# A change to a kernel

A Trainium2 kernel in raw Bass. Each change is traced through the code before it is run; then its result is given, and at the end why.

## The inputs

From the reference program:

~~~python
kernel_name = 'mk_xattn_ffn_d1_seqx_r4_0668e9'
~~~

The reference program's inputs, by name, type and shape:

~~~text
x: float32 [2, 1024, 256]
ctx_768: float32 [2, 77, 192]
L0_xattn_Wq: float32 [256, 512]
L0_xattn_Wk: float32 [192, 512]
L0_xattn_Wv: float32 [192, 512]
L0_xattn_Wo: float32 [512, 256]
L0_xattn_bo: float32 [256]
L0_ffn_w_gate: float32 [1024, 256]
L0_ffn_w_up: float32 [1024, 256]
L0_ffn_w_down: float32 [256, 1024]
~~~

## The kernel

This version passes the check below. Parts that the changes do not touch are left out, as marked.

~~~python
from contextlib import ExitStack
import concourse.bass as bass
from concourse import mybir
F32 = mybir.dt.float32
F32R = mybir.dt.float32r
F16 = mybir.dt.float16
BF16 = mybir.dt.bfloat16
ALU = mybir.AluOpType
ACT = mybir.ActivationFunctionType
AX_X = mybir.AxisListType.X
P = 128
B, S, D = 2, 1024, 256
CTX, DC = 77, 192
H, DH = 8, 64
INNER = H * DH
FF = 1024
PER_BATCH = S // P
TILES = B * PER_BATCH
KD = D // P
KC = 2
PC = DC // KC
HC = INNER // P
ROWS = H * CTX
HALF = ROWS // 2
PT = 5
PAD = PT * P
KF = FF // P
HF = FF // 2
LN_EPS = 1e-5
Q_EPS = 1e-5
SCALE = DH ** -0.5
QMAX = 127.0
F16_ZERO = 1536.0
MAGIC = float(2 ** 23 + 0x6600)
ROUND = float(3 * 2 ** 22)
XG = 4
NG = TILES // XG
WCH = 6
WC = 1024
WARM_UP = 9
def build(nc, x, ctx_t, wq_t, wk, wv, wo, bo, wg_t, wu_t, wd_t, out):
    with ExitStack() as stack:
        def sb(name, shape, dt=F32):
            return stack.enter_context(nc.sbuf_tensor(name, shape, dt))
        def sem(name):
            return stack.enter_context(nc.semaphore(name))
        x_sb = sb("x_sb", [P, TILES, D])
        xc_sb = sb("xc_sb", [P, TILES, D])
        ctx_sb = sb("ctx_sb", [PC, KC, B * CTX])
        wq_sb = sb("wq_sb", [P, HC, D])
        wk_sb = sb("wk_sb", [PC, KC, INNER])
        wv_sb = sb("wv_sb", [PC, KC, INNER])
        wo_sb = sb("wo_sb", [P, HC, D])
        bo_sb = sb("bo_sb", [1, D])
        w_sb = sb("w_sb", [P, WCH, WC])
        w_q = sb("w_q", [P, WCH, WC], BF16)
        ident = sb("ident", [P, P])
        ident16 = sb("ident16", [P, P], F16)
        ones = sb("ones", [P, P])
        bias_row = sb("bias_row", [1, P])
        minus_half = sb("minus_half", [P, TILES])
        kv_t = sb("kv_t", [P, HC, B * CTX])
        v_diag = sb("v_diag", [P, B, HC, 2 * P])
        a_hi = sb("a_hi", [P, B, KD, ROWS], F32R)
        a_lo = sb("a_lo", [P, B, KD, ROWS], F32R)
        bw_hi = sb("bw_hi", [P, B, PT, D], F32R)
        bw_lo = sb("bw_lo", [P, B, PT, D], F32R)
        xn_sb = sb("xn_sb", [P, 2, D])
        xt_hi = sb("xt_hi", [P, 2, KD, P], F32R)
        xt_lo = sb("xt_lo", [P, 2, KD, P], F32R)
        expd = sb("expd", [P, 2, ROWS])
# ... lines 72 to 89 left out
        w_gain = sb("w_gain", [P, 1])
        w_tmp = sb("w_tmp", [P, 2])
        x_amax = sb("x_amax", [P, TILES])
        x_step = sb("x_step", [P, TILES])
        x_inv = sb("x_inv", [P, TILES])
        x_mul = sb("x_mul", [P, TILES])
        x_step2 = sb("x_step2", [P, TILES])
        h_unit = sb("h_unit", [P, TILES])
        x_rounded = sb("x_rounded", [P, 2, D])
        xq_t = sb("xq_t", [P, 2, KD, P], BF16)
        g_relu = sb("g_relu", [P, 2, HF])
        g_sq = sb("g_sq", [P, 2, HF])
        h_sb = sb("h_sb", [P, 2, FF])
        h_least = sb("h_least", [P, TILES])
        h_unit_down = sb("h_unit_down", [P, TILES])
        h_amax = sb("h_amax", [P, 2])
        h_step = sb("h_step", [P, 2])
        h_mul = sb("h_mul", [P, 2])
        y_unit = sb("y_unit", [P, TILES])
        h_rounded = sb("h_rounded", [P, 2, FF])
        hq_t = sb("hq_t", [P, 2, KF, P], BF16)
        bank = [stack.enter_context(nc.psum_tensor(f"bank{n}", [P, 512], F32)) for n in range(8)]
        xt_ps = bank[6][:, 0:KD * P].rearrange("p (k q) -> p k q", k=KD)
        pt_ps = (bank[4][:, 0:3 * P], bank[5][:, 0:2 * P])
        PT_CUT = (slice(0, 3), slice(3, PT))
        ht_ps = [bank[4 + u][:, :].bitcast(F16) for u in range(2)]
        xq_ps = bank[6][:, 0:P].bitcast(F16)
        x_in = [sem(f"x_in{g}") for g in range(NG)]
        kq_in, vo_in, w_in = sem("kq_in"), sem("vo_in"), [sem(f"w_in{n}") for n in range(3)]
        ident_set, consts_set = sem("ident_set"), sem("consts_set")
        k_done, k_copied = sem("k_done"), sem("k_copied")
        v_done, v_copied, v_zeroed = sem("v_done"), sem("v_copied"), sem("v_zeroed")
        a_done, a_hi_done, a_lo_done = sem("a_done"), sem("a_hi_done"), sem("a_lo_done")
        bw_done, bw_hi_done, bw_lo_done = sem("bw_done"), sem("bw_hi_done"), sem("bw_lo_done")
        stats_done, mv_done, ve_done = sem("stats_done"), sem("mv_done"), sem("ve_done")
        rstd_done, xn_done = sem("rstd_done"), sem("xn_done")
        w_abs_done, w_sum_done, w_scaled = sem("w_abs_done"), sem("w_sum_done"), sem("w_scaled")
        w_consts = sem("w_consts")
        w_rounded, w_clipped, w_quantised = sem("w_rounded"), sem("w_clipped"), sem("w_quantised")
        pool_waited, dve_waited = sem("pool_waited"), sem("dve_waited")
        xt_done, xt_hi_done, xt_lo_done = sem("xt_done"), sem("xt_hi_done"), sem("xt_lo_done")
        scores_done, max_done, exp_done = sem("scores_done"), sem("max_done"), sem("exp_done")
        inv_done, probs_done = sem("inv_done"), sem("probs_done")
        pt_done, pt_hi_done, pt_lo_done = sem("pt_done"), sem("pt_hi_done"), sem("pt_lo_done")
        attn_done, x1_done = sem("attn_done"), sem("x1_done")
        stats2_done, ve2_done = sem("stats2_done"), sem("ve2_done")
        agg2_done, rstd2_done = sem("agg2_done"), sem("rstd2_done")
        xc_done, xamax_done = sem("xc_done"), sem("xamax_done")
        xcoef, least_done = sem("xcoef"), sem("least_done")
        xr_done, xqt_done, xqt_copied = sem("xr_done"), sem("xqt_done"), sem("xqt_copied")
        gate_up_done = sem("gate_up_done")
        relu_done, square_done, h_done = sem("relu_done"), sem("square_done"), sem("h_done")
        hamax_done, hstep_done, hmul_done = sem("hamax_done"), sem("hstep_done"), sem("hmul_done")
        yunit_done = sem("yunit_done")
        hr_done, ht_done, ht_copied = sem("hr_done"), sem("ht_done"), sem("ht_copied")
        down_done, y_done, stored = sem("down_done"), sem("y_done"), sem("stored")
        block = stack.enter_context(nc.Block())
        x_view = x.rearrange("b (p i) d -> p i b d", p=P)
        out_view = out.rearrange("b (p i) d -> p i b d", p=P)
        IG = XG // B
        def a_place(g):
            c, n = divmod(g, 4)
            first = n % 2 + 4 * (n // 2)
            return c, bank[g], slice(first, first + 3, 2)
        AG = 4 * KD
        def v_place(c):
            return bank[4 + c // 2][:, (c % 2) * B * CTX:(c % 2 + 1) * B * CTX]
        BW_GROUPS = [(b, kt, min(2, PT - kt), bank[(7, 4, 5)[kt // 2]]) for b in range(B) for kt in range(0, PT, 2)]
        BG = len(BW_GROUPS) // B
        def after(t, n):
            return not isinstance(t, int) or t >= n
        def inside(t):
            return not isinstance(t, int) or 0 <= t < TILES
        @block.sync
        def _(sp):
            def load_x(g):
                for b in range(B):
                    sp.dma_start(x_sb[:, g * XG + b:(g + 1) * XG:B, :],
                                 x_view[:, g * IG:(g + 1) * IG, b, :]).then_inc(x_in[g], 16)
            sp.dma_start(wk_sb[:, :, :], wk.rearrange("(c p) n -> p c n", p=PC)).then_inc(kq_in, 16)
            sp.dma_start(wq_sb[:, :, :], wq_t.rearrange("(c p) n -> p c n", p=P)).then_inc(kq_in, 16)
            load_x(0)
            load_x(1)
            for n, w in enumerate((wg_t, wu_t, wd_t)):
                sp.dma_start(w_sb[:, 2 * n:2 * n + 2, :].rearrange("p c n -> p (c n)").rearrange(
                    "p (k m) -> p k m", m=w.shape[1]), w.rearrange("(k p) m -> p k m", p=P)).then_inc(w_in[n], 16)
            load_x(2)
            load_x(3)
            with sp.Fori(0, PER_BATCH) as i:
                sp.wait_ge(y_done, i * B + B)
                for b in range(B):
                    sp.dma_start(out_view[:, bass.ds(i, 1), b, :],
                                 x_sb[:, bass.ds(i * B + b, 1), :]).then_inc(stored, 16)
            sp.wait_ge(stored, 16 * TILES)
        @block.gpsimd
        def _(pool):
            pool.memset(ident[:, :], 0.0).then_inc(ident_set, 1)
            pool.memset(ident16[:, :], 0.0).then_inc(ident_set, 1)
            pool.wait_ge(ident_set, 2)
            for m in (ident, ident16):
                pool.affine_select(out=m[:, :], in_=m[:, :], compare_op=ALU.not_equal, fill=1.0, base=0,
                                   pattern=[[-1, P]], channel_multiplier=1).then_inc(ident_set, 1)
            pool.memset(minus_half[:, :], -0.5).then_inc(consts_set, 1)
            pool.memset(probs[:, :, ROWS:PAD], 0.0).then_inc(consts_set, 1)
            pool.memset(bias_row[:, :], 0.0).then_inc(consts_set, 1)
            pool.memset(ones[:, :], 1.0).then_inc(consts_set, 1)
            pool.memset(v_diag[:, :, :, :], 0.0).then_inc(v_zeroed, 1)
            pool.wait_ge(consts_set, 4)
            pool.memset(probs[:, :, ROWS:ROWS + 1], 1.0).then_inc(consts_set, 1)
            pool.memset(bias_row[:, ROWS % P:ROWS % P + 1], 1.0).then_inc(consts_set, 1)
            def invert_std(g):
                tiles = slice(g * XG, (g + 1) * XG)
                pool.wait_ge(ve_done, g + 1)
                pool.tensor_tensor(rstd[:, tiles], var_eps[:, tiles], minus_half[:, tiles],
                                   ALU.pow).then_inc(rstd_done, 1)
            def normalise(t, u):
                pool.wait_ge(inv_done, t + 1)
                if after(t, 2):
                    pool.wait_ge(pt_done, 2 * t - 2)
                pool.tensor_tensor(probs[:, u, 0:ROWS].rearrange("p (h j) -> p h j", h=H),
                                   expd[:, u, :].rearrange("p (h j) -> p h j", h=H),
                                   inv_sum[:, u, :].unsqueeze(2).to_broadcast([P, H, CTX]),
                                   ALU.mult).then_inc(probs_done, 1)
            def centre(t, u):
                one = bass.ds(t, 1)
                pool.wait_ge(agg2_done, t + 1)
                pool.sem_inc(pool_waited, 1)
                pool.tensor_tensor(xc_sb[:, one, :], x_sb[:, one, :],
                                   mv2[:, u, 0:1].unsqueeze(1).to_broadcast([P, 1, D]),
                                   ALU.subtract).then_inc(xc_done, 1)
            def invert_std2(half):
                tiles = slice(half * PER_BATCH, (half + 1) * PER_BATCH)
                pool.wait_ge(ve2_done, (half + 1) * PER_BATCH)
                pool.tensor_tensor(rstd2[:, tiles], var_eps2[:, tiles], minus_half[:, tiles],
                                   ALU.pow).then_inc(rstd2_done, 1)
            for g in range(2):
                invert_std(g)
            normalise(0, 0)
            for g in range(2, NG):
                invert_std(g)
            normalise(1, 1)
            with pool.Fori(1, PER_BATCH - 1) as pair:
                t = 2 * pair
                for u in range(2):
                    normalise(t + u, u)
                    centre(t + u - 2, u)
            invert_std2(0)
            for t in range(TILES - 2, TILES + 2):
                if t < TILES:
                    normalise(t, t % 2)
                centre(t - 2, t % 2)
            invert_std2(1)
            def round_h(t, u):
                pool.wait_ge(hmul_done, t + 1)
                if after(t, 2):
                    pool.wait_ge(ht_done, t - 1)
                pool.sem_inc(pool_waited, 1)
                pool.tensor_scalar(h_rounded[:, u, :], h_sb[:, u, :], h_mul[:, u:u + 1], MAGIC, ALU.mult,
                                   ALU.add).then_inc(hr_done, 1)
            round_h(0, 0)
            round_h(1, 1)
            with pool.Fori(1, PER_BATCH) as pair:
                round_h(2 * pair, 0)
                round_h(2 * pair + 1, 1)
        @block.scalar
        def _(act):
            act.dma_start(ctx_sb[:, :, :], ctx_t.rearrange("(c p) n -> p c n", p=PC)).then_inc(kq_in, 16)
            act.dma_start(wv_sb[:, :, :], wv.rearrange("(c p) n -> p c n", p=PC)).then_inc(vo_in, 16)
            act.dma_start(wo_sb[:, :, :], wo.rearrange("(c p) n -> p c n", p=P)).then_inc(vo_in, 16)
            act.dma_start(bo_sb[:, :], bo.rearrange("(a n) -> a n", a=1)).then_inc(vo_in, 16)
            def split_xt(t, u):
                act.wait_ge(xt_done, t + 1)
                act.activation(xt_hi[:, u, :, :], xt_ps, ACT.Copy).then_inc(xt_hi_done, 1)
            def split_pt(t):
                for n in range(2):
                    act.wait_ge(pt_done, 2 * t + n + 1)
                    act.activation(pt_hi[:, PT_CUT[n], :], pt_ps[n].rearrange("p (k q) -> p k q", q=P),
                                   ACT.Copy).then_inc(pt_hi_done, 1)
            def exps(t, u, part):
                if part == 0:
                    act.wait_ge(max_done, t + 1)
                    if after(t, 2):
                        act.wait_ge(probs_done, t - 1)
                for h in range(part * H // 2, (part + 1) * H // 2):
                    ps = bank[2 * u + h // (H // 2)]
                    col = (h % (H // 2)) * CTX
                    last = act.activation(expd[:, u, h * CTX:(h + 1) * CTX], ps[:, col:col + CTX], ACT.Exp,
                                          bias=neg_max[:, u, h:h + 1], accum_out=exp_sum[:, u, h:h + 1])
                if part == 1:
                    last.then_inc(exp_done, 1)
            def split_bw(b):
                for n in range(b * BG, (b + 1) * BG):
                    _, kt, count, ps = BW_GROUPS[n]
                    act.wait_ge(bw_done, n + 1)
                    act.activation(bw_hi[:, b, kt:kt + count, :],
                                   ps[:, 0:count * D].rearrange("p (k d) -> p k d", k=count),
                                   ACT.Copy).then_inc(bw_hi_done, 1)
            def sum_w(n):
                act.wait_ge(w_in[n], 16)
                if n:
                    act.wait_ge(w_abs_done, n)
                act.activation(w_abs[:, :], w_sb[:, 2 * n:2 * n + 2, :].rearrange("p c n -> p (c n)"),
                               ACT.Abs, accum_out=w_sum[:, n:n + 1]).then_inc(w_abs_done, 1)
            def round_w(n):
                act.activation(w_sb[:, bass.ds(n, 1), :], w_sb[:, bass.ds(n, 1), :], ACT.Identity,
                               bias=w_tmp[:, 1:2], scale=w_scale[:, bass.ds(n, 1)]).then_inc(w_rounded, 1)
            def step(t, u):
                split_pt(t)
                if inside(t + 2):
                    exps(t + 2, u, 0)
                if inside(t + 4):
                    split_xt(t + 4, u)
                if inside(t + 2):
                    exps(t + 2, u, 1)
            act.wait_ge(k_done, 1)
            act.activation(kv_t[:, 0:3, :], bank[6][:, 0:3 * B * CTX].rearrange("p (c n) -> p c n", c=3),
                           ACT.Copy).then_inc(k_copied, 1)
            act.activation(kv_t[:, 3, :], bank[7][:, 0:B * CTX], ACT.Copy).then_inc(k_copied, 1)
            for g in range(AG):
                c, ps, heads = a_place(g)
                act.wait_ge(a_done, g + 1)
                act.activation(a_hi[:, :, c, :].rearrange("p b (h j) -> p h b j", h=H)[:, heads],
                               ps[:, 0:2 * B * CTX].rearrange("p (h b j) -> p h b j", h=2, b=B),
                               ACT.Copy, scale=SCALE).then_inc(a_hi_done, 1)
            split_xt(0, 0)
            act.wait_ge(v_done, 1)
            act.wait_ge(v_zeroed, 1)
            for c in range(2):
                for e in range(2):
                    col = (2 * CTX - P) * c + e * CTX
                    act.activation(v_diag[e * DH:(e + 1) * DH, :, c, col:col + CTX],
                                   v_place(c)[e * DH:(e + 1) * DH, :].rearrange("p (b j) -> p b j", b=B),
                                   ACT.Copy).then_inc(v_copied, 1)
            split_xt(1, 1)
            sum_w(0)
# ... lines 325 to 342 left out
            def gate_relu(t, f):
                act.wait_ge(gate_up_done, 2 * t + f + 1)
                if after(t, 1):
                    act.wait_ge(square_done, 2 * t + f - 1)
                act.activation(g_relu[:, f, :], bank[2 * f][:, :], ACT.Relu).then_inc(relu_done, 1)
            def gate_square(t, f):
                act.wait_ge(relu_done, 2 * t + f + 1)
                if after(t, 1):
                    act.wait_ge(h_done, 2 * t + f - 1)
                act.activation(g_sq[:, f, :], g_relu[:, f, :], ACT.Square).then_inc(square_done, 1)
            def copy_ht(t, u):
                act.wait_ge(ht_done, t + 1)
                if after(t, 2):
                    act.wait_ge(down_done, t - 1)
                act.activation(hq_t[:, u, :, :].rearrange("p k q -> p (k q)"), ht_ps[u], ACT.Copy,
                               bias=-F16_ZERO).then_inc(ht_copied, 1)
            def copy_xqt(t, u):
                act.wait_ge(xqt_done, t + 1)
                if after(t, 2):
                    act.wait_ge(gate_up_done, 2 * t - 2)
                act.activation(xq_t[:, u, :, :].rearrange("p k q -> p (k q)"), xq_ps, ACT.Copy,
                               bias=-F16_ZERO).then_inc(xqt_copied, 1)
            def ff_step(t, u):
                if inside(t + 2):
                    gate_relu(t + 2, 0)
                if inside(t + 2):
                    gate_square(t + 2, 0)
                if inside(t + 3):
                    copy_xqt(t + 3, 1 - u)
                if inside(t + 2):
                    gate_relu(t + 2, 1)
                if inside(t + 2):
                    gate_square(t + 2, 1)
                if inside(t):
                    copy_ht(t, u)
# ... lines 378 to 389 left out
        def _(dve):
            def ln_stats(g):
                dve.wait_ge(x_in[g], 16 * B)
                for t in range(g * XG, (g + 1) * XG):
                    dve.bn_stats(stats[:, t, :], x_sb[:, t, :]).then_inc(stats_done, 1)
                for t in range(g * XG, (g + 1) * XG):
                    dve.wait_ge(stats_done, t + 1)
                    dve.bn_aggr(mv[:, t, :], stats[:, t, :]).then_inc(mv_done, 1)
                dve.wait_ge(mv_done, (g + 1) * XG)
                dve.tensor_scalar(var_eps[:, g * XG:(g + 1) * XG], mv[:, g * XG:(g + 1) * XG, 1], LN_EPS, None,
                                  ALU.add).then_inc(ve_done, 1)
            def normalise_x(t, u):
                one = bass.ds(t, 1)
                if after(t, 2):
                    dve.wait_ge(xt_done, t - 1)
                dve.tensor_scalar(xn_sb[:, u, :].unsqueeze(1), x_sb[:, one, :],
                                  mv[:, one, 0:1].rearrange("p a b -> p (a b)"), rstd[:, one],
                                  ALU.subtract, ALU.mult).then_inc(xn_done, 1)
            def split_xt(t, u):
                dve.wait_ge(xt_hi_done, t + 1)
                dve.tensor_tensor(xt_lo[:, u, :, :], xt_ps, xt_hi[:, u, :, :].bitcast(F32),
                                  ALU.subtract).then_inc(xt_lo_done, 1)
            def score_max(t, u):
                dve.wait_ge(scores_done, t + 1)
                if after(t, 2):
                    dve.wait_ge(exp_done, t - 1)
                for n in range(2):
                    last = dve.tensor_reduce(neg_max[:, u, n * H // 2:(n + 1) * H // 2],
                                             bank[2 * u + n][:, 0:HALF].rearrange("p (h j) -> p h j", j=CTX),
                                             AX_X, ALU.max, negate=True)
                last.then_inc(max_done, 1)
            def invert(t, u):
                dve.wait_ge(exp_done, t + 1)
                dve.reciprocal(inv_sum[:, u, :], exp_sum[:, u, :]).then_inc(inv_done, 1)
            def split_pt(t):
                for n in range(2):
                    dve.wait_ge(pt_hi_done, 2 * t + n + 1)
                    dve.tensor_tensor(pt_lo[:, PT_CUT[n], :], pt_ps[n].rearrange("p (k q) -> p k q", q=P),
                                      pt_hi[:, PT_CUT[n], :].bitcast(F32), ALU.subtract).then_inc(pt_lo_done, 1)
            def split_bw(b):
                for n in range(b * BG, (b + 1) * BG):
                    _, kt, count, ps = BW_GROUPS[n]
                    dve.wait_ge(bw_hi_done, n + 1)
                    dve.tensor_tensor(bw_lo[:, b, kt:kt + count, :].rearrange("p k d -> p (k d)"), ps[:, 0:count * D],
                                      bw_hi[:, b, kt:kt + count, :].rearrange("p k d -> p (k d)").bitcast(F32),
                                      ALU.subtract).then_inc(bw_lo_done, 1)
            def residual(t, u):
                one = bass.ds(t, 1)
                dve.wait_ge(attn_done, t + 1)
                dve.tensor_tensor(x_sb[:, one, :], x_sb[:, one, :], bank[7][:, 0:D].unsqueeze(1),
                                  ALU.add).then_inc(x1_done, 1)
            def residual_stats(t, u):
                dve.wait_ge(x1_done, t + 1)
                dve.sem_inc(dve_waited, 1)
                dve.bn_stats(stats2[:, u, :].unsqueeze(1), x_sb[:, bass.ds(t, 1), :]).then_inc(stats2_done, 1)
            def aggregate(t, u):
                dve.wait_ge(stats2_done, t + 1)
                if after(t, 2):
                    dve.wait_ge(xc_done, t - 1)
                dve.sem_inc(dve_waited, 1)
                dve.bn_aggr(mv2[:, u, :], stats2[:, u, :]).then_inc(agg2_done, 1)
            def add_eps(t, u):
                dve.wait_ge(agg2_done, t + 1)
                dve.tensor_scalar(var_eps2[:, bass.ds(t, 1)], mv2[:, u, 1:2], LN_EPS, None,
                                  ALU.add).then_inc(ve2_done, 1)
            def magnitude(t):
                one = bass.ds(t, 1)
                dve.wait_ge(xc_done, t + 1)
                dve.tensor_reduce(x_amax[:, one], xc_sb[:, one, :], AX_X, ALU.max,
                                  apply_absolute_value=True).then_inc(xamax_done, 1)
            def clip_w(n):
                one = bass.ds(n, 1)
                dve.wait_ge(w_rounded, n + 1)
                dve.tensor_scalar(w_q[:, one, :], w_sb[:, one, :], ROUND, 1.0, ALU.subtract,
                                  ALU.min).then_inc(w_clipped, 1)
            def clip_w_below(n):
                one = bass.ds(n, 1)
                dve.wait_ge(w_clipped, n + 1)
                dve.tensor_scalar(w_q[:, one, :], w_q[:, one, :], -1.0, None, ALU.max).then_inc(w_quantised, 1)
            def step(t, u):
                if inside(t + 1):
                    invert(t + 1, 1 - u)
                if after(t, 1):
                    residual(t - 1, 1 - u)
                if inside(t + 4):
                    normalise_x(t + 4, u)
                if inside(t):
                    split_pt(t)
                if after(t, 1):
                    residual_stats(t - 1, 1 - u)
                if after(t, 2):
                    magnitude(t - 2)
                if after(t, 1):
                    aggregate(t - 1, 1 - u)
                if inside(t) and inside(t + 3):
                    score_max(t + 3, 1 - u)
                if inside(t + 4):
                    split_xt(t + 4, u)
                if not inside(t):
                    score_max(t + 3, 1 - u)
                if after(t, 1):
                    add_eps(t - 1, 1 - u)
            def quantiser_x(half):
                tiles = slice(half * PER_BATCH, (half + 1) * PER_BATCH)
                base = 8 * half
                dve.wait_ge(xamax_done, (half + 1) * PER_BATCH)
                dve.wait_ge(rstd2_done, half + 1)
                dve.tensor_tensor(x_step[:, tiles], x_amax[:, tiles], rstd2[:, tiles], ALU.mult).then_inc(xcoef, 1)
                dve.wait_ge(xcoef, base + 1)
                dve.tensor_scalar(x_step[:, tiles], x_step[:, tiles], Q_EPS, None, ALU.max).then_inc(xcoef, 1)
                dve.wait_ge(xcoef, base + 2)
                dve.reciprocal(x_inv[:, tiles], x_step[:, tiles]).then_inc(xcoef, 1)
                dve.tensor_tensor(x_step2[:, tiles], x_step[:, tiles], x_step[:, tiles], ALU.mult).then_inc(xcoef, 1)
                dve.wait_ge(xcoef, base + 4)
                dve.scalar_tensor_tensor(x_mul[:, tiles], x_inv[:, tiles], QMAX, rstd2[:, tiles], ALU.mult,
                                         ALU.mult).then_inc(xcoef, 1)
                dve.scalar_tensor_tensor(h_unit[:, tiles], x_step2[:, tiles], w_gain[:, 0:1], x_step[:, tiles],
                                         ALU.mult, ALU.mult).then_inc(xcoef, 1)
                dve.wait_ge(xcoef, base + 6)
                dve.reciprocal(x_inv[:, tiles], h_unit[:, tiles]).then_inc(xcoef, 1)
                dve.tensor_scalar(h_unit_down[:, tiles], h_unit[:, tiles], w_mean[:, 2:3], None,
                                  ALU.mult).then_inc(xcoef, 1)
                dve.wait_ge(xcoef, base + 8)
                dve.tensor_scalar(h_least[:, tiles], x_inv[:, tiles], Q_EPS, None, ALU.mult).then_inc(least_done, 1)
                dve.wait_ge(least_done, half + 1)
            ln_stats(0)
            dve.wait_ge(rstd_done, 1)
            normalise_x(0, 0)
            normalise_x(1, 1)
            for g in range(AG):
# ... lines 520 to 522 left out
                for b in range(B):
                    last = dve.scalar_tensor_tensor(
                        lo[:, b], ps[:, 0:2 * B * CTX].rearrange("p (h b j) -> p b h j", h=2, b=B)[:, b],
                        SCALE, hi[:, b].bitcast(F32), ALU.mult, ALU.subtract)
                last.then_inc(a_lo_done, 1)
            split_xt(0, 0)
            dve.wait_ge(v_done, 1)
# ... lines 530 to 551 left out
            dve.tensor_scalar(w_mean[:, 0:3], bank[6][:, 0:3], 1.0 / (FF * D), Q_EPS, ALU.mult,
                              ALU.max).then_inc(w_consts, 1)
            dve.memset(w_tmp[:, 1:2], ROUND).then_inc(w_consts, 1)
            dve.wait_ge(w_consts, 2)
            dve.reciprocal(w_scale[:, 0:WCH:2], w_mean[:, 0:3]).then_inc(w_consts, 1)
            dve.reciprocal(w_scale[:, 1:WCH:2], w_mean[:, 0:3]).then_inc(w_consts, 1)
            dve.tensor_scalar(w_tmp[:, 0:1], w_mean[:, 0:1], w_mean[:, 0:1], QMAX ** -3, ALU.mult,
                              ALU.mult).then_inc(w_consts, 1)
            dve.wait_ge(w_consts, 5)
            dve.tensor_scalar(w_gain[:, 0:1], w_tmp[:, 0:1], w_mean[:, 1:2], None, ALU.mult).then_inc(w_scaled, 1)
            dve.wait_ge(rstd_done, 2)
            step(0, 0)
            step(1, 1)
            dve.wait_ge(rstd_done, NG)
            with dve.Fori(1, PER_BATCH - 2) as pair:
                step(2 * pair, 0)
                clip_w(pair - 1)
                step(2 * pair + 1, 1)
                clip_w_below(pair - 1)
            def round_x(t, u):
                one = bass.ds(t, 1)
                if after(t, 2):
                    dve.wait_ge(xqt_done, t - 1)
                dve.tensor_scalar(x_rounded[:, u, :].unsqueeze(1), xc_sb[:, one, :], x_mul[:, one], MAGIC, ALU.mult,
                                  ALU.add).then_inc(xr_done, 1)
            def gated(t, u, f):
                dve.wait_ge(square_done, 2 * t + f + 1)
                if f == 0 and after(t, 2):
                    dve.wait_ge(hr_done, t - 1)
                dve.tensor_tensor(h_sb[:, u, f * HF:(f + 1) * HF], bank[2 * f + 1][:, :], g_sq[:, f, :],
                                  ALU.mult).then_inc(h_done, 1)
            def magnitude_h(t, u):
                dve.wait_ge(h_done, 2 * t + 2)
                dve.tensor_reduce(h_amax[:, u:u + 1], h_sb[:, u, :], AX_X, ALU.max,
                                  apply_absolute_value=True).then_inc(hamax_done, 1)
            def step_h(t, u):
                dve.wait_ge(hamax_done, t + 1)
                dve.tensor_scalar(h_step[:, u:u + 1], h_amax[:, u:u + 1], h_least[:, bass.ds(t, 1)], 1.0 / QMAX,
                                  ALU.max, ALU.mult).then_inc(hstep_done, 1)
            def invert_step_h(t, u):
                dve.wait_ge(hstep_done, t + 1)
                if after(t, 2):
                    dve.wait_ge(hr_done, t - 1)
                dve.reciprocal(h_mul[:, u:u + 1], h_step[:, u:u + 1]).then_inc(hmul_done, 1)
            def unit_y(t, u):
                dve.tensor_scalar(y_unit[:, bass.ds(t, 1)], h_step[:, u:u + 1], h_unit_down[:, bass.ds(t, 1)], None,
                                  ALU.mult).then_inc(yunit_done, 1)
            def finish(t, u):
                one = bass.ds(t, 1)
                dve.wait_ge(yunit_done, t + 1)
                dve.wait_ge(down_done, t + 1)
                dve.scalar_tensor_tensor(x_sb[:, one, :], bank[7][:, 0:D].unsqueeze(1), y_unit[:, one],
                                         x_sb[:, one, :], ALU.mult, ALU.add).then_inc(y_done, 1)
            def ff_step(t, u):
                if inside(t + 1) and after(t, -1):
                    gated(t + 1, 1 - u, 1)
                if after(t, 2):
                    finish(t - 2, u)
                if inside(t + 1) and after(t, -1):
                    magnitude_h(t + 1, 1 - u)
                if inside(t + 1) and after(t, -1):
                    step_h(t + 1, 1 - u)
                if inside(t + 2):
                    gated(t + 2, u, 0)
                if inside(t + 1) and after(t, -1):
                    invert_step_h(t + 1, 1 - u)
                if inside(t + 1) and after(t, -1):
                    unit_y(t + 1, 1 - u)
                if inside(t + 4):
                    round_x(t + 4, u)
            for t in range(TILES - 4, TILES):
                step(t, t % 2)
                if t == TILES - 4:
                    clip_w(WCH - 1)
                    clip_w_below(WCH - 1)
                if t == TILES - 3:
                    quantiser_x(0)
                    round_x(0, 0)
                if t == TILES - 2:
                    ff_step(-3, 1)
            last_u = (TILES - 1) % 2
            residual(TILES - 1, last_u)
            residual_stats(TILES - 1, last_u)
            magnitude(TILES - 2)
            aggregate(TILES - 1, last_u)
            add_eps(TILES - 1, last_u)
            ff_step(-2, 0)
            magnitude(TILES - 1)
            for t in range(-1, 2):
                ff_step(t, t % 2)
                if t == 0:
                    quantiser_x(1)
            with dve.Fori(1, PER_BATCH - 2) as pair:
                ff_step(2 * pair, 0)
                ff_step(2 * pair + 1, 1)
            for t in range(TILES - 4, TILES):
                ff_step(t, t % 2)
            for t in range(TILES - 2, TILES):
                finish(t, t % 2)
        @block.tensor
        def _(pe):
            W2 = B * CTX
            def project(w, places, done):
                for c in range(HC):
                    for k in range(KC):
                        last = pe.matmul(places[c], w[:, k, c * P:(c + 1) * P], ctx_sb[:, k, :],
                                         start=(k == 0), stop=(k == KC - 1))
                last.then_inc(done, 1)
            def project_values(b):
                for n in range(b * BG, (b + 1) * BG):
# ... lines 662 to 664 left out
                    for kt in range(first, first + count):
# ... lines 666 to 670 left out
                        if kt == PT - 1:
                            last = pe.matmul(o, bias_row[:, :], bo_sb[:, :], start=False, stop=True)
                    last.then_inc(bw_done, 1)
            def transpose_x(t, u):
                pe.wait_ge(xn_done, t + 1)
                if after(t, 1):
                    pe.wait_ge(xt_lo_done, t)
                for k in range(KD):
                    last = pe.transpose(xt_ps[:, k, :], xn_sb[:, u, k * P:(k + 1) * P], ident[:, :])
                last.then_inc(xt_done, 1)
            def scores(t, u):
                pe.wait_ge(xt_lo_done, t + 1)
# ... lines 683 to 685 left out
                for left, rights in ((xt_hi, (a_hi, a_lo)), (xt_lo, (a_hi,))):
                    for k in range(KD):
                        for right in rights:
# ... lines 689 to 692 left out
                            n += 1
                last.then_inc(scores_done, 1)
            def transpose_p(t, u):
                pe.wait_ge(probs_done, t + 1)
                if after(t, 1):
                    pe.wait_ge(pt_lo_done, 2 * t)
                for n in range(2):
                    for k in range(PT_CUT[n].start, PT_CUT[n].stop):
                        q = (k - PT_CUT[n].start) * P
                        last = pe.transpose(pt_ps[n][:, q:q + P], probs[:, u, k * P:(k + 1) * P], ident[:, :])
                    last.then_inc(pt_done, 1)
            def attend(t, u):
                pe.wait_ge(pt_lo_done, 2 * t + 2)
                if after(t, 1):
                    pe.wait_ge(x1_done, t)
                n = 0
                for left, rights in ((pt_hi, (bw_hi, bw_lo)), (pt_lo, (bw_hi,))):
                    for k in range(PT):
                        for right in rights:
                            last = pe.matmul(bank[7][:, 0:D], left[:, k, :], right[:, u, k, :],
                                             start=(n == 0), stop=(n == 3 * PT - 1))
                            n += 1
                last.then_inc(attn_done, 1)
            def step(t, u):
                transpose_p(t, u)
                if inside(t + 3):
                    scores(t + 3, 1 - u)
                if inside(t + 4):
                    transpose_x(t + 4, u)
                attend(t, u)
# ... lines 723 to 728 left out
            for g in range(AG):
                c, ps, heads = a_place(g)
                for n, h in enumerate(range(heads.start, heads.stop, heads.step)):
                    rows = slice((h % 2) * DH, (h % 2 + 1) * DH)
                    last = pe.matmul(ps[:, n * W2:(n + 1) * W2], wq_sb[rows, h // 2, c * P:(c + 1) * P],
                                     kv_t[rows, h // 2, :], start=True, stop=True)
                last.then_inc(a_done, 1)
            pe.wait_ge(a_lo_done, 6)
            pe.wait_ge(vo_in, 48)
# ... lines 738 to 745 left out
            pe.wait_ge(v_copied, 2 * HC)
            pe.wait_ge(consts_set, 6)
            project_values(0)
            scores(2, 0)
            project_values(1)
            pe.wait_ge(w_abs_done, 3)
            pe.wait_ge(xt_lo_done, 4)
            pe.matmul(bank[6][:, 0:3], ones[:, :], w_sum[:, 0:3], start=True, stop=True).then_inc(w_sum_done, 1)
            pe.wait_ge(bw_lo_done, 2 * BG)
            pe.wait_ge(w_consts, 1)
# ... lines 756 to 760 left out
            def transpose_xq(t, u):
                pe.wait_ge(xr_done, t + 1)
                if after(t, 1):
                    pe.wait_ge(xqt_copied, t)
                for k in range(KD):
                    half_words = x_rounded[:, u, k * P:(k + 1) * P].bitcast(F16)[:, 0:2 * P:2]
                    last = pe.transpose(xq_ps[:, k * P:(k + 1) * P], half_words, ident16[:, :])
                last.then_inc(xqt_done, 1)
            def gate_up(t, u, f):
                if f == 0:
                    pe.wait_ge(xqt_copied, t + 1)
                if after(t, 1):
                    pe.wait_ge(h_done, 2 * t + f - 1)
                for m in range(2):
                    for k in range(KD):
                        last = pe.matmul(bank[2 * f + m][:, :], xq_t[:, u, k, :],
                                         w_q[:, 2 * m + k, f * HF:(f + 1) * HF],
                                         start=(k == 0), stop=(k == KD - 1))
                last.then_inc(gate_up_done, 1)
            def transpose_h(t, u):
                pe.wait_ge(hr_done, t + 1)
                if after(t, 2):
                    pe.wait_ge(ht_copied, t - 1)
                for k in range(KF):
                    half_words = h_rounded[:, u, k * P:(k + 1) * P].bitcast(F16)[:, 0:2 * P:2]
                    last = pe.transpose(ht_ps[u][:, k * P:(k + 1) * P], half_words, ident16[:, :])
                last.then_inc(ht_done, 1)
            def down(t, u):
                pe.wait_ge(ht_copied, t + 1)
                if after(t, 1):
                    pe.wait_ge(y_done, t)
                for k in range(KF):
                    rhs = w_q[:, 4 + k // 4, (k % 4) * D:(k % 4 + 1) * D]
                    last = pe.matmul(bank[7][:, 0:D], hq_t[:, u, k, :], rhs, start=(k == 0), stop=(k == KF - 1))
                last.then_inc(down_done, 1)
            def ff_step(t, u):
                if inside(t + 2):
                    gate_up(t + 2, u, 0)
                if inside(t + 3):
                    transpose_xq(t + 3, 1 - u)
                if inside(t + 2):
                    gate_up(t + 2, u, 1)
                if inside(t):
                    transpose_h(t, u)
                if after(t, 1):
                    down(t - 1, 1 - u)
            for t in range(TILES - 4, TILES):
                step(t, t % 2)
                if t == TILES - 2:
                    pe.wait_ge(xt_lo_done, TILES)
                    ff_step(-3, 1)
            pe.wait_ge(exp_done, TILES)
            pe.wait_ge(w_quantised, WCH)
            ff_step(-2, 0)
            ff_step(-1, 1)
            pe.wait_ge(pt_lo_done, 2 * TILES)
            pe.wait_ge(x1_done, TILES)
            for t in range(2):
                ff_step(t, t)
            with pe.Fori(1, PER_BATCH - 2) as pair:
                ff_step(2 * pair, 0)
                ff_step(2 * pair + 1, 1)
            for t in range(TILES - 4, TILES):
                ff_step(t, t % 2)
            down(TILES - 1, (TILES - 1) % 2)
def kernel(x, ctx_768, L0_xattn_Wq, L0_xattn_Wk, L0_xattn_Wv, L0_xattn_Wo, L0_xattn_bo,
           L0_ffn_w_gate, L0_ffn_w_up, L0_ffn_w_down):
    import numpy as np
# ... lines 829 to 845 left out
    ins = [nc.dram_tensor(k, a.shape, F32, kind="ExternalInput").ap() for k, a in arrays.items()]
    out = nc.dram_tensor("out", (B, S, D), F32, kind="ExternalOutput").ap()
# ... lines 848 to 850 left out
~~~

## The check

Each version is built for the chip and then run in the instruction-level simulator with its race detector on. The run must end, and the outputs must be finite and agree with the reference within bounds. A version can fail by a data race, a semaphore race, a deadlock, NaN or inf, wrong values, a read of memory that it has not written, or a refusal by the build. The simulator fills memory that was never written with NaN and refuses most reads of bytes that still belong to an earlier tile.

## Change 1, to the kernel above

~~~diff
--- before.py
+++ after.py
@@ -53,10 +53,13 @@
         wo_sb = sb("wo_sb", [P, HC, D])
         bo_sb = sb("bo_sb", [1, D])
         w_sb = sb("w_sb", [P, WCH, WC])
-        w_q = sb("w_q", [P, WCH, WC], BF16)
+        w_q = sb("w_q", [P, WCH, WC], F16)
         ident = sb("ident", [P, P])
         ident16 = sb("ident16", [P, P], F16)
         ones = sb("ones", [P, P])
+        ones16 = sb("ones16", [P, 1], F16)
+        offset_row = sb("offset_row", [1, P], F16)
+        down_sum = sb("down_sum", [1, D], F16)
         bias_row = sb("bias_row", [1, P])
         minus_half = sb("minus_half", [P, TILES])
         kv_t = sb("kv_t", [P, HC, B * CTX])
@@ -96,7 +99,7 @@
         x_step2 = sb("x_step2", [P, TILES])
         h_unit = sb("h_unit", [P, TILES])
         x_rounded = sb("x_rounded", [P, 2, D])
-        xq_t = sb("xq_t", [P, 2, KD, P], BF16)
+        xq_t = sb("xq_t", [P, 2, KD, P], F16)
         g_relu = sb("g_relu", [P, 2, HF])
         g_sq = sb("g_sq", [P, 2, HF])
         h_sb = sb("h_sb", [P, 2, FF])
@@ -107,12 +110,13 @@
         h_mul = sb("h_mul", [P, 2])
         y_unit = sb("y_unit", [P, TILES])
         h_rounded = sb("h_rounded", [P, 2, FF])
-        hq_t = sb("hq_t", [P, 2, KF, P], BF16)
+        hq_t = sb("hq_t", [P, 2, KF, P], F16)
         bank = [stack.enter_context(nc.psum_tensor(f"bank{n}", [P, 512], F32)) for n in range(8)]
         xt_ps = bank[6][:, 0:KD * P].rearrange("p (k q) -> p k q", k=KD)
         pt_ps = (bank[4][:, 0:3 * P], bank[5][:, 0:2 * P])
         PT_CUT = (slice(0, 3), slice(3, PT))
         ht_ps = [bank[4 + u][:, :].bitcast(F16) for u in range(2)]
+        down_sum_ps = bank[5][0:1, 0:D]
         xq_ps = bank[6][:, 0:P].bitcast(F16)
         x_in = [sem(f"x_in{g}") for g in range(NG)]
         kq_in, vo_in, w_in = sem("kq_in"), sem("vo_in"), [sem(f"w_in{n}") for n in range(3)]
@@ -141,6 +145,7 @@
         relu_done, square_done, h_done = sem("relu_done"), sem("square_done"), sem("h_done")
         hamax_done, hstep_done, hmul_done = sem("hamax_done"), sem("hstep_done"), sem("hmul_done")
         yunit_done = sem("yunit_done")
+        down_summed, down_sum_set = sem("down_summed"), sem("down_sum_set")
         hr_done, ht_done, ht_copied = sem("hr_done"), sem("ht_done"), sem("ht_copied")
         down_done, y_done, stored = sem("down_done"), sem("y_done"), sem("stored")
         block = stack.enter_context(nc.Block())
@@ -197,6 +202,8 @@
             pool.wait_ge(consts_set, 4)
             pool.memset(probs[:, :, ROWS:ROWS + 1], 1.0).then_inc(consts_set, 1)
             pool.memset(bias_row[:, ROWS % P:ROWS % P + 1], 1.0).then_inc(consts_set, 1)
+            pool.memset(ones16[:, :], 1.0).then_inc(consts_set, 1)
+            pool.memset(offset_row[:, :], -F16_ZERO).then_inc(consts_set, 1)
             def invert_std(g):
                 tiles = slice(g * XG, (g + 1) * XG)
                 pool.wait_ge(ve_done, g + 1)
@@ -222,6 +229,12 @@
                 pool.wait_ge(ve2_done, (half + 1) * PER_BATCH)
                 pool.tensor_tensor(rstd2[:, tiles], var_eps2[:, tiles], minus_half[:, tiles],
                                    ALU.pow).then_inc(rstd2_done, 1)
+            def round_x(t, u):
+                pool.wait_ge(least_done, t // PER_BATCH + 1)
+                if t >= 2:
+                    pool.wait_ge(xqt_done, t - 1)
+                pool.tensor_scalar(x_rounded[:, u, :], xc_sb[:, t, :], x_mul[:, t:t + 1], MAGIC, ALU.mult,
+                                   ALU.add).then_inc(xr_done, 1)
             for g in range(2):
                 invert_std(g)
             normalise(0, 0)
@@ -238,19 +251,33 @@
                 if t < TILES:
                     normalise(t, t % 2)
                 centre(t - 2, t % 2)
+                if t == TILES - 1:
+                    round_x(0, 0)
+                    round_x(1, 1)
             invert_std2(1)
             def round_h(t, u):
                 pool.wait_ge(hmul_done, t + 1)
                 if after(t, 2):
                     pool.wait_ge(ht_done, t - 1)
-                pool.sem_inc(pool_waited, 1)
                 pool.tensor_scalar(h_rounded[:, u, :], h_sb[:, u, :], h_mul[:, u:u + 1], MAGIC, ALU.mult,
                                    ALU.add).then_inc(hr_done, 1)
-            round_h(0, 0)
-            round_h(1, 1)
-            with pool.Fori(1, PER_BATCH) as pair:
-                round_h(2 * pair, 0)
-                round_h(2 * pair + 1, 1)
+            def step_h(t, u):
+                pool.wait_ge(hamax_done, t + 1)
+                if after(t, 2):
+                    pool.wait_ge(hmul_done, t - 1)
+                pool.tensor_scalar(h_step[:, u:u + 1], h_amax[:, u:u + 1], h_least[:, t:t + 1], 1.0 / QMAX,
+                                   ALU.max, ALU.mult).then_inc(hstep_done, 1)
+            def unit_y(t, u):
+                pool.wait_ge(hstep_done, t + 1)
+                pool.tensor_scalar(y_unit[:, t:t + 1], h_step[:, u:u + 1], h_unit_down[:, t:t + 1], None,
+                                   ALU.mult).then_inc(yunit_done, 1)
+            for t in range(-2, TILES):
+                if inside(t + 1):
+                    step_h(t + 1, (t + 1) % 2)
+                    unit_y(t + 1, (t + 1) % 2)
+                    round_h(t + 1, (t + 1) % 2)
+                if inside(t + 4):
+                    round_x(t + 4, t % 2)
         @block.scalar
         def _(act):
             act.dma_start(ctx_sb[:, :, :], ctx_t.rearrange("(c p) n -> p c n", p=PC)).then_inc(kq_in, 16)
@@ -354,8 +381,8 @@
                 act.wait_ge(ht_done, t + 1)
                 if after(t, 2):
                     act.wait_ge(down_done, t - 1)
-                act.activation(hq_t[:, u, :, :].rearrange("p k q -> p (k q)"), ht_ps[u], ACT.Copy,
-                               bias=-F16_ZERO).then_inc(ht_copied, 1)
+                act.activation(hq_t[:, u, :, :].rearrange("p k q -> p (k q)").bitcast(F32), bank[4 + u][:, :],
+                               ACT.Copy).then_inc(ht_copied, 1)
             def copy_xqt(t, u):
                 act.wait_ge(xqt_done, t + 1)
                 if after(t, 2):
@@ -568,12 +595,6 @@
                 clip_w(pair - 1)
                 step(2 * pair + 1, 1)
                 clip_w_below(pair - 1)
-            def round_x(t, u):
-                one = bass.ds(t, 1)
-                if after(t, 2):
-                    dve.wait_ge(xqt_done, t - 1)
-                dve.tensor_scalar(x_rounded[:, u, :].unsqueeze(1), xc_sb[:, one, :], x_mul[:, one], MAGIC, ALU.mult,
-                                  ALU.add).then_inc(xr_done, 1)
             def gated(t, u, f):
                 dve.wait_ge(square_done, 2 * t + f + 1)
                 if f == 0 and after(t, 2):
@@ -584,18 +605,11 @@
                 dve.wait_ge(h_done, 2 * t + 2)
                 dve.tensor_reduce(h_amax[:, u:u + 1], h_sb[:, u, :], AX_X, ALU.max,
                                   apply_absolute_value=True).then_inc(hamax_done, 1)
-            def step_h(t, u):
-                dve.wait_ge(hamax_done, t + 1)
-                dve.tensor_scalar(h_step[:, u:u + 1], h_amax[:, u:u + 1], h_least[:, bass.ds(t, 1)], 1.0 / QMAX,
-                                  ALU.max, ALU.mult).then_inc(hstep_done, 1)
             def invert_step_h(t, u):
                 dve.wait_ge(hstep_done, t + 1)
                 if after(t, 2):
                     dve.wait_ge(hr_done, t - 1)
                 dve.reciprocal(h_mul[:, u:u + 1], h_step[:, u:u + 1]).then_inc(hmul_done, 1)
-            def unit_y(t, u):
-                dve.tensor_scalar(y_unit[:, bass.ds(t, 1)], h_step[:, u:u + 1], h_unit_down[:, bass.ds(t, 1)], None,
-                                  ALU.mult).then_inc(yunit_done, 1)
             def finish(t, u):
                 one = bass.ds(t, 1)
                 dve.wait_ge(yunit_done, t + 1)
@@ -609,16 +623,10 @@
                     finish(t - 2, u)
                 if inside(t + 1) and after(t, -1):
                     magnitude_h(t + 1, 1 - u)
-                if inside(t + 1) and after(t, -1):
-                    step_h(t + 1, 1 - u)
                 if inside(t + 2):
                     gated(t + 2, u, 0)
                 if inside(t + 1) and after(t, -1):
                     invert_step_h(t + 1, 1 - u)
-                if inside(t + 1) and after(t, -1):
-                    unit_y(t + 1, 1 - u)
-                if inside(t + 4):
-                    round_x(t + 4, u)
             for t in range(TILES - 4, TILES):
                 step(t, t % 2)
                 if t == TILES - 4:
@@ -626,9 +634,6 @@
                     clip_w_below(WCH - 1)
                 if t == TILES - 3:
                     quantiser_x(0)
-                    round_x(0, 0)
-                if t == TILES - 2:
-                    ff_step(-3, 1)
             last_u = (TILES - 1) % 2
             residual(TILES - 1, last_u)
             residual_stats(TILES - 1, last_u)
@@ -639,6 +644,9 @@
             magnitude(TILES - 1)
             for t in range(-1, 2):
                 ff_step(t, t % 2)
+                if t == -1:
+                    dve.wait_ge(down_summed, 1)
+                    dve.tensor_copy(down_sum[:, :], down_sum_ps).then_inc(down_sum_set, 1)
                 if t == 0:
                     quantiser_x(1)
             with dve.Fori(1, PER_BATCH - 2) as pair:
@@ -786,12 +794,13 @@
                     last = pe.transpose(ht_ps[u][:, k * P:(k + 1) * P], half_words, ident16[:, :])
                 last.then_inc(ht_done, 1)
             def down(t, u):
+                if after(t, 1):
+                    pe.wait_ge(y_done, t)
+                pe.matmul(bank[7][:, 0:D], offset_row[:, :], down_sum[:, :], start=True, stop=False)
                 pe.wait_ge(ht_copied, t + 1)
-                if after(t, 1):
-                    pe.wait_ge(y_done, t)
                 for k in range(KF):
                     rhs = w_q[:, 4 + k // 4, (k % 4) * D:(k % 4 + 1) * D]
-                    last = pe.matmul(bank[7][:, 0:D], hq_t[:, u, k, :], rhs, start=(k == 0), stop=(k == KF - 1))
+                    last = pe.matmul(bank[7][:, 0:D], hq_t[:, u, k, :], rhs, start=False, stop=(k == KF - 1))
                 last.then_inc(down_done, 1)
             def ff_step(t, u):
                 if inside(t + 2):
@@ -815,8 +824,14 @@
             ff_step(-1, 1)
             pe.wait_ge(pt_lo_done, 2 * TILES)
             pe.wait_ge(x1_done, TILES)
-            for t in range(2):
-                ff_step(t, t)
+            pe.wait_ge(consts_set, 8)
+            for k in range(KF):
+                last = pe.matmul(down_sum_ps, ones16[:, :], w_q[:, 4 + k // 4, (k % 4) * D:(k % 4 + 1) * D],
+                                 start=(k == 0), stop=(k == KF - 1))
+            last.then_inc(down_summed, 1)
+            ff_step(0, 0)
+            pe.wait_ge(down_sum_set, 1)
+            ff_step(1, 1)
             with pe.Fori(1, PER_BATCH - 2) as pair:
                 ff_step(2 * pair, 0)
                 ff_step(2 * pair + 1, 1)
~~~

### Trace

1. Hunks in order.
- `w_q`, `xq_t`, `hq_t` go from BF16 to F16. New SBUF: `ones16 [P,1]`, `offset_row [1,P]`, `down_sum [1,D]`, all F16.
- New PSUM view `down_sum_ps = bank[5][0:1, 0:D]`. New semaphores `down_summed`, `down_sum_set`.
- Pool: two memsets take `consts_set` from 6 to 8. `round_x`, `step_h`, `unit_y` move here from DVE, in an unrolled loop from -2 to 15. `round_h` loses its `sem_inc`.
- ACT: `copy_ht` becomes an F32 copy of `bank[4+u]` with no bias.
- DVE: the three helpers and `ff_step(-3, 1)` go. A wait and a `tensor_copy` into `down_sum` come after `ff_step(-1)`.
- PE: `down` opens with `offset_row x down_sum`. Eight column-sum matmuls write bank 5 before `ff_step(0,0)`.

2. Arithmetic of the F16 path. MAGIC leaves 0x6600+q in the low half of each fp32 word, which as fp16 is 1536+q, with |q| at most 127. `w_q` holds -1, 0 or 1. A column sum over 1024 rows is at most 1024, exact in fp16. The offset product is at most 1536*1024 = 1572864. The other partial sums stay below 1663*1024 = 1702912, under 2^24. So -1536*sum(w) + sum((1536+q)w) = sum(qw) exactly. Before `clip_w_below`, `w_q` may hold a negative value below -1, and the max then replaces it. `copy_xqt` still subtracts 1536, so its q is exact too.

3. `copy_ht` moves two fp16 in one fp32 word. Does the fp32 path spoil the bits? The high half is 0x6581 to 0x667f, so the fp32 exponent field is about 203 or 204: finite and normal. Copy with scale 1 and bias 0 preserves it. Shapes: 1024 F16 viewed as 512 F32, against a bank of 512. All 1024 halves are written by the eight transposes of `transpose_h`. The offset for u=1 is 1024 F16, a whole number of words. ScalarE may read PSUM and write SBUF.

4. Allocation. Growth is 2+256+512 bytes. The printed large buffers plus estimates for the left-out ones come to around 200 KiB, with several KiB free. `ones16` is 2 bytes wide; whether the allocator rounds the next address up is not printed. The element alignment rule of the Trainium skill's SBUF page would bite if it did not; this stays a small unknown.

5. `consts_set`. Does `pe.wait_ge(consts_set, 6)` still mean the first six? All increments come from Pool's queue. Increments 7 and 8 follow the probs and bias_row memsets in the same queue, and the PSUM page of the Trainium skill calls that queue strict FIFO. Each core finishes its own share in order, and an instruction completes only when all eight are done, so the sixth precedes the seventh. PE waits for 8 before reading `ones16` and, later, `offset_row`.

6. Pool `round_x`. It reads `x_mul` and `xc_sb`. For t<8 it waits `least_done` 1. DVE increments that after `xcoef` 8 (so `x_mul`, `h_unit_down` are written) and after `xamax_done` 8, each magnitude having waited on `xc_done`. Thus Pool's own centre writes are ordered through semaphores. For t=8, at loop t=4, it waits `least_done` 2, which covers tiles 8 to 15. `x_rounded[u]` is reused after `xqt_done` t-1, which is transpose t-2.

7. `step_h`, `unit_y`. `h_least` for tile 0: `round_x(0)` has already waited `least_done`. Tile 8: `step_h(8)` is at loop t=7, after the t=4 wait. `h_step` WAR: invert(t-2) is covered by `hmul_done` t-1; `unit_y(t-2)` precedes `round_h(t-2)` in the queue, and `gated(t,u,0)` waits `hr_done` t-1 before `hamax_done` t+1 can arise. `unit_y` waits `hstep_done`.

8. `h_amax` is now read on Pool. Can `magnitude_h(t)` overwrite it too soon? DVE waited `hstep_done` t-1 in `invert_step_h(t-2)`, earlier in its own queue. For t=2: `hstep_done` 1 is met in DVE `ff_step(-1)`, and `magnitude_h(2)` comes in `ff_step(1)`. Ordered. `h_mul` is rewritten after `hr_done` t-1. `finish` waits `yunit_done` t+1.

9. Deadlock at the hand-over. PE after `step(14)` needs `xr_done` 1. Pool issues it after `normalise(15)` (`inv_done` 16, `pt_done` 28) and `centre(13)` (`agg2_done` 14). DVE `step(14)` gives both: its `split_pt(14)` needs transposes PE did in `step(14)`, and `magnitude(12)` needs `xc_done` 13, given by Pool at t=14. `quantiser_x(0)` sits after `step(13)`, with `rstd2_done` 1 from `invert_std2(0)` before t=14. No cycle. Then `centre(14)` needs `agg2_done` 15 from DVE `step(15)`; DVE `magnitude(14)` needs only that centre. ACT's tail is left out, but PE's `attend(14)` already requires ACT's split of tile 14.

10. Start of the FF loop. Pool t=-2: `round_x(2)` waits `xqt_done` 1. PE `ff_step(-2)` transposes tile 1 on `xr_done` 2; `ff_step(-1)` needs `h_done` 1 and 2 and `xr_done` 3. DVE `ff_step(-1)` gives `h_done` 2 and 3 and waits `hstep_done` 1, which Pool supplies at t=-1. PE then sums columns and raises `down_summed`; nothing there waits on later DVE work. DVE copies and raises `down_sum_set`. PE `ff_step(0)` needs `h_done` 4 from DVE `ff_step(0)`, after the copy. `quantiser_x(1)` follows DVE `ff_step(0)`, with `rstd2_done` 2 already issued before Pool's loop.

11. Middle trip t=6. Pool `step_h(7)` needs `hamax_done` 8 from DVE `ff_step(6)`, where `finish(4)` needs `down_done` 5 from PE `ff_step(5)`. DVE `gated(8,0)` needs `hr_done` 7, from Pool trip 5. Pool `round_h(7)` needs `ht_done` 6, and `round_x(10)` needs `xqt_done` 9; both come from PE `ff_step(5)`. PE `transpose_xq(9)` needs `xr_done` 10, from Pool trip 5. Last: Pool t=14 does tile 15, t=15 nothing.

12. Bank 5. The last earlier user is `pt_ps[1]`, closed by `pt_lo_done` 32 before the sums. The next user is `transpose_h(1,1)`, in `ff_step(1,1)` after `pe.wait_ge(down_sum_set, 1)`. ACT `copy_ht(0)` touches bank 4 only. The DVE copy waits `down_summed`. `w_q` chunks 4 and 5 are complete by `w_quantised` 6.

13. Bank 7. The offset matmul has `start=True`, covers 128 partitions by 256 columns, and comes after `y_done` t, or `x1_done` 16 for tile 0. The later eight use `start=False` in the same region, so they add. Nothing else of PE comes between them. Operands with K=1 match, [1,128] and [1,256].

14. Removed pieces. DVE's `ff_step(-3,1)` did only `round_x(1,1)`, now on Pool. `pool_waited` has no waiter in the printed lines; the `sem_inc` carried no order that a wait used.

15. Weighing: no fault was found. The riskiest new access is the column sum in bank 5 against `transpose_h(1)`, closed by `pe.wait_ge(down_sum_set, 1)`; next is `h_amax` across engines, closed by `hstep_done`. The residual doubt is the 2-byte tensor's placement. The forecast is a pass.

Verdict before the run: it passes the check (chance of passing: 88 in 100).

### Result

The version passed the check. It also gave the right result on a Trainium2 chip.

## Why change 1 passed

A near version failed with a data race:

~~~text
PsumBankConflict: PSUM bank conflict (core 0): DVE READ(bank6) and the earlier PE WRITE(bank6) both use PSUM bank 6, partitions 0-31, and nothing orders them: the earlier instruction is PE instruction #620 and engine DVE is only synchronized with PE instructions through #618.
Prior Instruction I-1881 :  PE Matmult out=[dt.float16@bank6_set+128:[[1024, 128], [1, 128]]] in=[dt.float16@ident16_set:[[128, 128], [1, 128]], dt.float16@x_rounded_set+768:[[1024, 128], [2, 128]]] start_tensor_calc=True stop_tensor_calc=True is_transpose=True tile_size=(128, 128) tile_position=(0, 0)  update:S[xqt_done]++1
[cut]
~~~

From that version to this one:

~~~diff
--- before.py
+++ after.py
@@ -117,5 +117,5 @@
         PT_CUT = (slice(0, 3), slice(3, PT))
         ht_ps = [bank[4 + u][:, :].bitcast(F16) for u in range(2)]
-        down_sum_ps = bank[6][0:1, D:2 * D]
+        down_sum_ps = bank[5][0:1, 0:D]
         xq_ps = bank[6][:, 0:P].bitcast(F16)
         x_in = [sem(f"x_in{g}") for g in range(NG)]
@@ -642,9 +642,10 @@
             add_eps(TILES - 1, last_u)
             ff_step(-2, 0)
-            dve.wait_ge(down_summed, 1)
-            dve.tensor_copy(down_sum[:, :], down_sum_ps).then_inc(down_sum_set, 1)
             magnitude(TILES - 1)
             for t in range(-1, 2):
                 ff_step(t, t % 2)
+                if t == -1:
+                    dve.wait_ge(down_summed, 1)
+                    dve.tensor_copy(down_sum[:, :], down_sum_ps).then_inc(down_sum_set, 1)
                 if t == 0:
                     quantiser_x(1)
@@ -820,4 +821,8 @@
             pe.wait_ge(exp_done, TILES)
             pe.wait_ge(w_quantised, WCH)
+            ff_step(-2, 0)
+            ff_step(-1, 1)
+            pe.wait_ge(pt_lo_done, 2 * TILES)
+            pe.wait_ge(x1_done, TILES)
             pe.wait_ge(consts_set, 8)
             for k in range(KF):
@@ -825,11 +830,7 @@
                                  start=(k == 0), stop=(k == KF - 1))
             last.then_inc(down_summed, 1)
-            ff_step(-2, 0)
-            ff_step(-1, 1)
-            pe.wait_ge(pt_lo_done, 2 * TILES)
-            pe.wait_ge(x1_done, TILES)
+            ff_step(0, 0)
             pe.wait_ge(down_sum_set, 1)
-            for t in range(2):
-                ff_step(t, t)
+            ff_step(1, 1)
             with pe.Fori(1, PER_BATCH - 2) as pair:
                 ff_step(2 * pair, 0)
~~~

The risky access is the column sum: PE writes `down_sum_ps`, and DVE reads it while PE goes on. A bank with another PE writer needs an order both before and after. In bank 5, `pe.wait_ge(pt_lo_done, 2 * TILES)` closes the attention reads before the sums, and `down_summed` orders the DVE copy behind them. PE's `ff_step(0, 0)` then writes banks 0 to 3, bank 6 and bank 4. The next write to bank 5 is `transpose_h(1, 1)`, in `ff_step(1, 1)`, behind `pe.wait_ge(down_sum_set, 1)`. That wait also protects `down(0, 0)`, which first reads `down_sum`.

The near version put the sum in `bank[6][0:1, D:2 * D]` and ran `ff_step(-2, 0)` and `ff_step(-1, 1)` before waiting for `down_sum_set`. Those steps transpose into `xq_ps`, in the same bank at other columns. The message names a DVE read and a PE transpose in bank 6, partitions 0-31. Its source offset 768 is the second block of slot 1, likely `transpose_xq(1, 1)`; the DVE reader is likely the `tensor_copy`. The PSUM page of the Trainium skill gives the rule: two engines in one bank and quadrant need an order even at disjoint columns.

The trace in hindsight. The forecast was right. Step 12 decided it, with the `pt_lo_done` value of 32 before the sums and the `down_sum_set` wait before `transpose_h(1,1)`; step 10 showed that the hand-over does not deadlock. Step 4 rested on an estimate over left-out allocations, and step 9 partly on ACT's left-out tail. The build and the simulator pass settle space, the placement of `ones16` and that tail for the check, and the chip run gave the right result.

To carry over. When a one-off result is put into a PSUM bank while its producer goes on, list that engine's next writes to the whole bank, not just to the same columns, and check that the reader's completion is awaited before the first of them.
